# A change to a kernel

A Trainium2 kernel in Tile for eight cores. Each change is traced through the code before it is run; then its result is given, and at the end why.

## The reference

~~~python
import numpy as np
import jax
import jax.numpy as jnp
def _softmax(x, axis=-1):
    return jax.nn.softmax(x, axis=axis)
def _gelu(x):
    return jax.nn.gelu(x, approximate=True)
def _silu(x):
    return jax.nn.silu(x)
def _sigmoid(x):
    return jax.nn.sigmoid(x)
def _layernorm(x, axis=-1, eps=1e-5):
    m = jnp.mean(x, axis=axis, keepdims=True)
    v = jnp.var(x, axis=axis, keepdims=True)
    return (x - m) / jnp.sqrt(v + eps)
def _scatter_add(tgt, idx, src, axis=0):
    return tgt.at[idx].add(src)
def _segment_sum(src, seg, n):
    return jax.ops.segment_sum(src, seg, n)
kernel_name = 'mk_adj_preln_d2_adj_512_4bbcff'
def setup_float32(seed: int = 0):
    np.random.seed(seed)
    _w = jnp.asarray
    def _rec_inputs():
        import jax
        import jax.numpy as jnp
        _gk = jax.random.key(0)
        x = -0.0003929 + 0.9999 * jax.random.normal(jax.random.fold_in(_gk, 1), (128, 128, 512), jnp.float32)
        _w = (1.0 + jnp.arange(128, dtype=jnp.float32)) ** -0.5
        _w = _w / _w.mean()
        _pij = jnp.clip(0.0625 * _w[:, None] * _w[None, :], 0.0, 1.0)
        _a = jax.random.uniform(jax.random.fold_in(_gk, 2), (128, 128)) < _pij
        _a = jnp.logical_or(_a, jnp.eye(128, dtype=bool))
        _af = _a.astype(jnp.float32)
        _af = _af * jax.random.uniform(jax.random.fold_in(_gk, 3), (128, 128), jnp.float32, 0.05, 1)
        adj = _af
        return x, adj
    x, adj = _rec_inputs()
    def _L0_gnn_setup():
        import jax, jax.numpy as jnp
        import numpy as np
        B, N, D, O = (8, 4096, 512, 512)
        key = jax.random.key(0)
        k1, k2, k3, k4 = jax.random.split(key, 4)
        x = jax.random.normal(k1, (B, N, D), dtype=jnp.float32)
        adj = jax.random.uniform(k2, (N, N), dtype=jnp.float32)
        weight = jax.random.normal(k3, (D, O), dtype=jnp.float32) * 0.02
        bias = jax.random.normal(k4, (O,), dtype=jnp.float32) * 0.02
        return {'x': x, 'adj': adj, 'weight': weight, 'bias': bias}
    _L0_gnn_all = _L0_gnn_setup()
    _L0_gnn_in = {k: v for k, v in _L0_gnn_all.items() if k in ('weight', 'bias', )}
    del _L0_gnn_all
    def _L1_gnn_setup():
        import jax, jax.numpy as jnp
        import numpy as np
        B, N, D, H = (16, 1025, 512, 8)
        LN_EPS = 1e-05
        def _make_mask(key, n):
            n_proto = n - 1
            adj = jax.random.bernoulli(key, 0.03, (n_proto, n_proto)).astype(jnp.float32)
            adj = jnp.clip(adj + adj.T + jnp.eye(n_proto, dtype=jnp.float32), 0.0, 1.0)
            mask = jnp.zeros((n, n), dtype=jnp.float32)
            mask = mask.at[0, :].set(1.0).at[:, 0].set(1.0)
            mask = mask.at[1:, 1:].set(adj)
            return mask
        key = jax.random.key(0)
        ks = jax.random.split(key, 7)
        s = 1.0 / np.sqrt(D)
        return {'x': jax.random.normal(ks[0], (B, N, D), dtype=jnp.float32), 'w_qkv': jax.random.uniform(ks[1], (D, 3 * D), dtype=jnp.float32, minval=-s, maxval=s), 'w_proj': jax.random.uniform(ks[2], (D, D), dtype=jnp.float32, minval=-s, maxval=s), 'b_proj': jnp.zeros((D,), dtype=jnp.float32), 'ln_gamma': jnp.ones((D,), dtype=jnp.float32), 'ln_beta': jnp.zeros((D,), dtype=jnp.float32), 'attn_mask': _make_mask(ks[3], N)}
    _L1_gnn_all = _L1_gnn_setup()
    _L1_gnn_in = {k: v for k, v in _L1_gnn_all.items() if k in ('w_qkv', 'w_proj', 'b_proj', 'ln_gamma', 'ln_beta', )}
    del _L1_gnn_all
    return {
        "x": x,
        "adj": adj,
        "L0_gnn_weight": _L0_gnn_in["weight"],
        "L0_gnn_bias": _L0_gnn_in["bias"],
        "L1_gnn_w_qkv": _L1_gnn_in["w_qkv"],
        "L1_gnn_w_proj": _L1_gnn_in["w_proj"],
        "L1_gnn_b_proj": _L1_gnn_in["b_proj"],
        "L1_gnn_ln_gamma": _L1_gnn_in["ln_gamma"],
        "L1_gnn_ln_beta": _L1_gnn_in["ln_beta"],
    }
def reference_float32(x, adj, L0_gnn_weight, L0_gnn_bias, L1_gnn_w_qkv, L1_gnn_w_proj, L1_gnn_b_proj, L1_gnn_ln_gamma, L1_gnn_ln_beta):
    import jax
    import jax.numpy as jnp
    def _L0_gnn_ref(x, adj, weight, bias):
        import jax, jax.numpy as jnp
        import numpy as np
        B, N, D, O = (8, 4096, 512, 512)
        y = jnp.einsum('nm,bmd->bnd', adj, x)
        out = jnp.einsum('bnd,do->bno', y, weight) + bias
        return out
    def _L1_gnn_ref(x, w_qkv, w_proj, b_proj, ln_gamma, ln_beta, attn_mask):
        import jax, jax.numpy as jnp
        import numpy as np
        B, N, D, H = (16, 1025, 512, 8)
        LN_EPS = 1e-05
        def _make_mask(key, n):
            n_proto = n - 1
            adj = jax.random.bernoulli(key, 0.03, (n_proto, n_proto)).astype(jnp.float32)
            adj = jnp.clip(adj + adj.T + jnp.eye(n_proto, dtype=jnp.float32), 0.0, 1.0)
            mask = jnp.zeros((n, n), dtype=jnp.float32)
            mask = mask.at[0, :].set(1.0).at[:, 0].set(1.0)
            mask = mask.at[1:, 1:].set(adj)
            return mask
        b, n, d = x.shape
        hd = d // H
        scale = hd ** (-0.5)
        qkv = (x @ w_qkv).reshape(b, n, 3, H, hd).transpose(2, 0, 3, 1, 4)
        q, k, v = (qkv[0], qkv[1], qkv[2])
        attn = jnp.einsum('bhnd,bhmd->bhnm', q, k) * scale
        attn = jnp.where(attn_mask[None, None] == 0, -jnp.inf, attn)
        attn = jax.nn.softmax(attn, axis=-1)
        o = jnp.einsum('bhnm,bhmd->bhnd', attn, v).transpose(0, 2, 1, 3).reshape(b, n, d)
        o = o @ w_proj + b_proj
        mu = jnp.mean(o, axis=-1, keepdims=True)
        var = jnp.mean(jnp.square(o - mu), axis=-1, keepdims=True)
        ln = (o - mu) * jax.lax.rsqrt(var + LN_EPS) * ln_gamma + ln_beta
        return o + ln
    h = jnp.maximum(_layernorm(x, axis=-1), 0.0)
    x = x + _L0_gnn_ref(h, adj, L0_gnn_weight, L0_gnn_bias)
    h = jnp.maximum(_layernorm(x, axis=-1), 0.0)
    x = x + _L1_gnn_ref(h, L1_gnn_w_qkv, L1_gnn_w_proj, L1_gnn_b_proj, L1_gnn_ln_gamma, L1_gnn_ln_beta, adj)
    return x
def setup_inputs():
    return {k: jnp.asarray(v).astype(jnp.bfloat16) for k, v in setup_float32(0).items()}
def reference(**inputs):
    out = reference_float32(**{k: v.astype(jnp.float32) for k, v in inputs.items()})
    return jax.tree.map(lambda v: v.astype(jnp.bfloat16), out)
~~~

## The kernel

This version passes the check below. Lines that stand in the diff are not repeated here, as marked.

~~~python
import concourse.bass as bass
import concourse.libnrt as libnrt
from concourse import mybir
from concourse.masks import make_identity
F32 = mybir.dt.float32
BF = mybir.dt.bfloat16
AF = mybir.ActivationFunctionType
OP = mybir.AluOpType
AX = mybir.AxisListType
ET = mybir.EngineType
NB = 16
N = 128
D = 512
H = 8
NEG = -1.0e30
# ... lines 16 to 80 stand in the diff
def _route(arm):
    rank = arm.logical % 8
    base = int(arm) - int(arm) % 8
    root = next(k for k in range(base, base + 8) if libnrt.ArmIdentity(k, n=ARMS).logical % 8 == 0)
    mask = libnrt.get_dma_mask_from_physical(int(arm) % 128, root % 128)
    return rank, root % 8, arm.pa.rid, mask
def kernel(tc, ins, outs):
    nc = tc.nc
    x, adj = ins["x"], ins["adj"]
    out = outs[0]
    out_v = out.rearrange("(r b) n d -> b r n d", r=8)
    from contextlib import ExitStack
    with ExitStack() as es:
# ... lines 94 to 99 stand in the diff
        ps_o = es.enter_context(tc.psum_pool(name="ps_o", bufs=1))
        engs = {"A": nc.scalar, "D": nc.vector, "P": nc.gpsimd}
        adj_sb = const.tile([N, N], BF, name="adj_sb")
        nc.scalar.dma_start(out=adj_sb[:], in_=adj[:, :])
        xs = [None] * NB
        def load_x(b, eng):
            t = xin.tile([N, D], BF, name="x_t")
            eng.dma_start(out=t[:], in_=x[b])
            xs[b] = t
# ... lines 109 to 133 stand in the diff
            for k in range(2):
                nc.sync.dma_start(out=wp[j * 64:(j + 1) * 64, 2 * k:2 * k + 2, :], in_=wp_v[j, :, k])
# ... lines 136 to 141 stand in the diff
        ident = const.tile([128, 128], BF, name="ident")
        make_identity(nc, ident[:])
        warm = const.tile([128, 128], BF, name="warm")
        nc.vector.memset(warm[:], 0.0)
        ones = const.tile([1, 128], BF, name="ones")
        nc.vector.memset(ones[:], 1.0)
        mhalf = const.tile([128, 1], F32, name="mhalf")
        nc.vector.memset(mhalf[:], -0.5)
        mask = const.tile([N, N], BF, name="mask")
        vbufs = []
        for i in range(4):
            v = const.tile([N, H, 65], BF, name=f"vb{i}")
            nc.vector.memset(v[:, :, 64:65], 1.0)
            vbufs.append(v)
        adjT = const.tile([N, N], BF, name="adjT")
        gather = nc.dram_tensor("gather", [NB, 7, N, D], BF)
        late = const.tile([N, NL, 7, D], BF, name="late")
        s_ps = ps_s.tile([128, 2, 4, 128], F32, name="s_ps")
        L = [dict() for _ in range(NB)]
# ... lines 161 to 170 stand in the diff
            else:
                engs[e].tensor_copy(out=out, in_=in_)
        def bn(b, key, src, part=""):
            s6 = L[b].get("s6" + key)
            if s6 is None:
                s6 = L[b]["s6" + key] = st.tile([128, 2, 6], F32, name="s6" + key)
            nc.vector.bn_stats(out=s6[:, 1 if part == "b" else 0, :], in_=src)
        def ag(b, key, k=1):
            mv = st.tile([128, 2], F32, name="mv" + key)
            nc.vector.bn_aggr(out=mv[:], in_=L[b]["s6" + key][:, 0:k, :])
            L[b]["mv" + key] = mv
            L[b]["mu" + key] = mv[:, 0:1]
        def ve(b, key, e):
            t = st.tile([128, 1], F32, name="ve" + key)
            engs[e].tensor_scalar(out=t[:], in0=L[b]["mv" + key][:, 1:2], scalar1=EPS, scalar2=None, op0=OP.add)
            L[b]["ve" + key] = t
        def rs(b, key):
            t = st.tile([128, 1], F32, name="rs" + key)
            nc.gpsimd.tensor_tensor(out=t[:], in0=L[b]["ve" + key][:], in1=mhalf[:], op=OP.pow)
            L[b]["rs" + key] = t[:]
        def o_h(b, e):
            h = wB.tile([N, D], BF, name="h")
            nc.vector.tensor_scalar(out=h[:], in0=xs[b][:], scalar1=L[b]["mu1"], scalar2=0.0, op0=OP.subtract, op1=OP.max)
            L[b]["h"] = h
        def o_adjr(b, e):
            adjr = wB.tile([N, N], BF, name="adjr")
            engs[e].tensor_scalar(out=adjr[:], in0=adjT[:], scalar1=L[b]["rs1"], scalar2=1.0, op0=OP.mult, op1=OP.mult)
            L[b]["adjr"] = adjr
        def o_xb(b, e):
            xb = wB.tile([N, D], BF, name="xb")
            engs[e].tensor_tensor(out=xb[:], in0=xs[b][:], in1=b0[:], op=OP.add)
            L[b]["xb"] = xb
        def o_y(b, e):
            h, adjr = L[b]["h"], L[b]["adjr"]
            t = ps.tile([128, D], F32, name="mm")
            for c in range(4):
                nc.tensor.matmul(t[:, c * 128:(c + 1) * 128], lhsT=h[:, c * 128:(c + 1) * 128], rhs=adjr[:], start=True, stop=True)
            L[b]["yp"] = t
        def o_yT(b, e):
# ... lines 210 to 232 stand in the diff
            z = L[b]["z2"]
            t = ps.tile([128, D], BF, name="mm")
            for c in range(4):
                nc.tensor.transpose(t[:, c * 128:(c + 1) * 128], z[:, c * 128:(c + 1) * 128], ident[:])
            L[b]["hTp"] = t
        def o_hT(b, e):
            hT = wB.tile([128, D], BF, name="hT")
            if e == "A":
                nc.scalar.activation(out=hT[:], in_=L[b]["hTp"][:], func=AF.Relu)
            else:
                nc.vector.tensor_scalar(out=hT[:], in0=L[b]["hTp"][:], scalar1=0.0, scalar2=None, op0=OP.max)
            L[b]["hT"] = hT
        def qk(b, i):
            hT = L[b]["hT"]
            t = ps.tile([128, D], F32, name="mm")
            for j in range(4):
                for c in range(4):
                    nc.tensor.matmul(t[:, j * 128:(j + 1) * 128], lhsT=wqkv[i][:, c, j * 128:(j + 1) * 128], rhs=hT[:, c * 128:(c + 1) * 128], start=c == 0, stop=c == 3)
            L[b]["QK"[i]] = t
        def o_qT(b, e):
            o = wB.tile([128, D], BF, name="qT")
            if e == "A":
                nc.scalar.mul(out=o[:], in_=L[b]["Q"][:], mul=0.125)
            else:
                nc.vector.tensor_scalar(out=o[:], in0=L[b]["Q"][:], scalar1=0.125, scalar2=None, op0=OP.mult)
            L[b]["qT"] = o
        def o_kT(b, e):
            o = wB.tile([128, D], BF, name="kT")
            copy(e, o[:], L[b]["K"][:])
            L[b]["kT"] = o
        def o_V(b, e):
            t = ps.tile([128, D], F32, name="mm")
            rows_mm(t[:], L[b]["hT"], wqkv[2], range(4))
            L[b]["vp"] = t
        def o_vb(b, e):
            copy(e, vbufs[b % 4][:, :, 0:64], L[b]["vp"][:].rearrange("p (h d) -> p h d", h=H))
        def o_S(b, e):
            qT, kT = L[b]["qT"], L[b]["kT"]
            if b == 0:
                for e in range(2):
                    nc.tensor.matmul(s_ps[:, e], lhsT=ident[:], rhs=mask[:].unsqueeze(1).to_broadcast([N, 4, N]), start=True, stop=False, skip_group_check=True)
            for j in range(4):
                for e in range(2):
                    nc.tensor.matmul(s_ps[:, e, j, :], lhsT=qT[e * 64:(e + 1) * 64, j * 128:(j + 1) * 128], rhs=kT[e * 64:(e + 1) * 64, j * 128:(j + 1) * 128], start=False, stop=j == 3, skip_group_check=True)
        def o_sd(b, e):
            nc.scalar.copy(out=s_ps[:].rearrange("p e j n -> p (e j) n"), in_=mask[:].unsqueeze(1).to_broadcast([N, 8, N]))
        def js(b, k):
            return (2 * k, 2 * k + 2) if b >= LB else (0, 4)
        def ks(b, k):
            return (k, k + 1) if b >= LB else (0, 2)
        def mx(b, k):
            lo, hi = ks(b, k)
            t = st.tile([128, 2, 4], F32, name=f"negm{k}")
            L[b]["negm", k] = t
            if k == 0:
                L[b]["negm", 1] = t
            nc.vector.tensor_reduce(out=t[:, lo:hi], in_=s_ps[:, lo:hi], axis=AX.X, op=OP.max, negate=True)
        def ex(b, k):
            L[b]["p", k] = wB.tile([128, 4, 128], BF, name=f"p{k}")
            for g in range(4):
                nc.scalar.activation(out=L[b]["p", k][:, g, :], in_=s_ps[:, k, g, :], func=AF.Exp, bias=L[b]["negm", k][:, k, g:g + 1], scale=1.0)
        def tp(b, k):
            if k == 0 or b >= LB:
                t = ps.tile([128, 8, 128], BF, name="mm")
                L[b]["pTp0"] = L[b].get("pTp0", t)
                L[b]["pTp1"] = t
            for g in range(4):
                nc.tensor.transpose(L[b][f"pTp{k}"][:, k * 4 + g, :], L[b]["p", k][:, g, :], ident[:])
        def pT(b, k, e):
            if b >= LB:
                L[b]["pT", k] = t = wB.tile([128, 4, 128], BF, name=f"pTs{k}")
                copy(e, t[:], L[b][f"pTp{k}"][:, k * 4:k * 4 + 4, :])
            else:
                t = wB.tile([128, 8, 128], BF, name="pT")
                copy(e, t[:], L[b]["pTp0"][:])
                L[b]["pT", 0], L[b]["pT", 1] = t[:, 0:4, :], t[:, 4:8, :]
        def av(b, k):
            if k == 0:
                o = ps_o.tile([128, 2, 512], F32, name="o_ps")
                L[b]["ov"] = o[:, :, 0:260].rearrange("p k (g f) -> p k g f", f=65)
            v = vbufs[b % 4]
            for g in range(4):
                nc.tensor.matmul(L[b]["ov"][:, k, g, :], lhsT=L[b]["pT", k][:, g, :], rhs=v[:, 2 * g + k, :], start=True, stop=True)
        def rec(b, k):
            lo, hi = ks(b, k)
            L[b]["r", k] = r = st.tile([128, 2, 4], F32, name=f"r{k}")
            nc.vector.reciprocal(out=r[:, lo:hi], in_=L[b]["ov"][:, lo:hi, :, 64])
        def on(b, k):
            lo, hi = ks(b, k)
            L[b]["on", k] = wB.tile([128, D], BF, name=f"on{k}")
            nc.vector.tensor_tensor(out=L[b]["on", k][:].rearrange("p (k g f) -> p k g f", k=2, f=64)[:, lo:hi], in0=L[b]["ov"][:, lo:hi, :, 0:64],
                                    in1=L[b]["r", k][:, lo:hi].unsqueeze(3).to_broadcast([128, hi - lo, 4, 64]), op=OP.mult)
        def tro(b, k):
            lo, hi = js(b, k)
            L[b]["oTp", k] = ps.tile([128, D], BF, name="mm")
            for c in range(lo, hi):
                nc.tensor.transpose(L[b]["oTp", k][:, c * 128:(c + 1) * 128], L[b]["on", k][:, c * 128:(c + 1) * 128], ident[:])
        def oT(b, k, e):
            lo, hi = js(b, k)
            L[b]["oT", k] = wB.tile([128, D], BF, name=f"oT{k}")
            copy(e, L[b]["oT", k][:, lo * 128:hi * 128], L[b]["oTp", k][:, lo * 128:hi * 128])
        def o_pr0(b, e):
            if b < LB:
                t = ps.tile([128, D], F32, name="mm")
                rows_mm(t[:], L[b]["oT", 0], wp, range(4))
                L[b]["pr"] = [t[:]]
            else:
                L[b]["pr"] = []
# ... lines 341 to 359 stand in the diff
            L[b]["w"] = w
        def o_z3(b, e):
            z = wB.tile([N, D], BF, name="z3")
            nc.vector.tensor_scalar(out=z[:], in0=L[b]["ob"][:], scalar1=L[b]["mu3"], scalar2=L[b]["rs3"], op0=OP.subtract, op1=OP.mult)
# ... lines 364 to 374 stand in the diff
            def send(b, e):
                ot = L[b]["ot"]
                first = not sent
                sent.append(b)
                for arm in tc.SwitchCoreId([ET.Pool, ET.SP], n=ARMS):
                    rank, pid, rid, mask_ = _route(arm)
                    if rank == 0:
                        base = int(arm) - int(arm) % 8
                        inc = 0
                        if first:
                            cc.wait_entry_barrier(synchronizes=[])
                        for k in range(base, base + 8):
                            if k != int(arm):
                                inc += libnrt.get_dma_mask_from_physical(k % 128, int(arm) % 128).bit_count()
                        nc.sync.dma_start(out=out_v[b, 0], in_=ot[:])
                        if b < NB - NL:
                            cc.wait_inc(cc.sems[b], inc, acquire=[gather[b]])
                            nc.sync.dma_start(out=out_v[b, 1:8], in_=gather[b])
                        else:
                            cc.wait_inc(cc.sems[b], inc, acquire=[late[:, b - NB + NL]])
                            nc.sync.dma_start(out=out_v[b, 1:8].rearrange("r n d -> n r d"), in_=late[:, b - NB + NL])
                    else:
# ... lines 397 to 408 stand in the diff
            for k in "123":
# ... lines 410 to 442 stand in the diff
~~~

## The check

Each version is built for the chip and then run in the instruction-level simulator with its race detector on. The run must end, and the outputs must be finite and agree with the reference within bounds. A version can fail by a data race, a semaphore race, a deadlock, NaN or inf, wrong values, a read of memory that it has not written, or a refusal by the build. The simulator fills memory that was never written with NaN and refuses most reads of bytes that still belong to an earlier tile. Tile gives a tile its slot at its first write; tiles of one tag take their slots in the order in which the code first writes them, while other ready work may be reordered; a deadlock over slots is found when the kernel is built.

## Change 1, to the kernel above

~~~diff
--- before.py
+++ after.py
@@ -16,65 +16,66 @@
 EPS = 1e-5
 ARMS = 256
 NL = 2
+F = 4
 LB = 14
 ORDER = """
-    bn1.0.D ag1.0.D ve1.0.D h.0.D rs1.0.P bn1.1.D adjr.0.P xb.0.D xb.1.D y.0.E ag1.1.D ve1.1.D h.1.D yT.0.A rs1.1.P
-    bn1.2.D o1.0.E adjr.1.P bn1.3.D xb.2.P ag1.2.D xb.3.D y.1.E x1.0.D yT.1.A ve1.2.D h.2.D x1b.0.P o1.1.E bn2.0.D ag1.3.D
-    ag2.0.D h.3.D rs1.2.P x1.1.D adjr.2.D ve1.3.D bn2.1.D y.2.E rs1.3.P yT.2.A x1b.1.D ag2.1.D adjr.3.D ve2.0.D o1.2.E
-    bn1.4.D rs2.0.P ve2.1.D ag1.4.D xb.4.P z2.0.D y.3.E h.4.D trh.0.E x1.2.D yT.3.A rs2.1.P hT.0.D o1.3.E ve1.4.D x1b.2.P
-    bn2.2.D z2.1.D K.0.E ag2.2.D x1.3.D rs1.4.P bn1.5.D trh.1.E x1b.3.P V.0.E kT.0.D hT.1.D xb.5.P Q.0.E adjr.4.D vb.0.D
-    ve2.2.D bn1.6.D K.1.E rs2.2.P qT.0.A bn2.3.D xb.6.P S.0.E z2.2.D kT.1.D y.4.E trh.2.E yT.4.A V.1.E ag2.3.D mx0.0.D
-    o1.4.E hT.2.D vb.1.A ve2.3.D bn1.7.D ex0.0.A rs2.3.P K.2.E ag1.5.D x1.4.D xb.7.P ex1.0.A h.5.D tp0.0.E ve1.5.D z2.3.D
-    Q.1.E rs1.5.P bn2.4.D kT.2.A adjr.5.P bn1.8.D sd.1.A tp1.0.E y.5.E qT.1.D xb.8.P trh.3.E yT.5.A pT0.0.D S.1.E hT.3.A
-    ag2.4.D ag1.6.D o1.5.E bn1.9.D h.6.D mx0.1.D K.3.E x1.5.D av0.0.E ex0.1.A av1.0.E V.2.E rec0.0.D ve1.6.D xb.9.P
-    ve2.4.D on0.0.D kT.3.A tp0.1.E bn2.5.D ex1.1.A tro0.0.E rs2.4.P Q.2.E vb.2.D rs1.6.P oT0.0.A ag2.5.D z2.4.D tp1.1.E
-    sd.2.A adjr.6.D Q.3.E ve2.5.D ag1.7.D bn1.10.D rs2.5.P h.7.D pT0.1.A ve1.7.D z2.5.D rs1.7.P ag1.8.D bn1.11.D qT.3.A
-    y.6.E h.8.D pr0.0.E qT.2.A adjr.7.D ve1.8.D ag1.9.D yT.6.A bn1.12.D rs1.8.P S.2.E h.9.D adjr.8.P ob0.0.D av0.1.E
-    av1.1.E y.7.E rec0.1.D y.8.E bn3a.0.D yT.7.A trh.4.E o1.6.E yT.8.A on0.1.D hT.4.A ag3.0.D mx0.2.D tro0.1.E K.4.E
-    oT0.1.A x1.6.D ex0.2.A pr0.1.E ve3.0.D w.0.D rs3.0.P ve1.9.D xb.10.D kT.4.A rs1.9.P trh.5.E bn2.6.D ex1.2.A tp0.2.E
-    x1b.4.P o1.7.E z3.0.D ob0.1.D hT.5.A zg.0.P ag2.6.D tp1.2.E ag1.10.D sd.3.A bn3a.1.D K.5.E x1.7.D adjr.9.P pT0.2.A
-    S.3.E ag3.1.D w.1.P h.10.D ve3.1.D y.9.E fin.0.D kT.5.A mx0.3.D o1.8.E yT.9.A rs3.1.P send.0.P av0.2.E z3.1.D av1.2.E
-    x1b.5.P ex0.3.A Q.4.E x1.8.D zg.1.D xb.11.P V.3.E ex1.3.A rec0.2.D ve2.6.D ve1.10.D on0.2.D bn1.14.D qT.4.A rs2.6.P
-    o1.9.E sd.4.A vb.3.D rs1.10.P fin.1.P tro0.2.E z2.6.D tp0.3.E x1.9.D oT0.2.A S.4.E bn2.7.D tp1.3.E adjr.10.P pr0.2.E
-    send.1.P pT0.3.D xb.12.P ag2.7.D mx0.4.D y.10.E av0.3.E av1.3.E yT.10.A trh.6.E Q.5.E ob0.2.D ex0.4.A hT.6.D w.2.P
-    V.4.E bn3a.2.D qT.5.A rec0.3.D ex1.4.A ag3.2.D ve2.7.D K.6.E on0.3.D x1b.6.P ve3.2.D bn2.8.D vb.4.A tro0.3.E rs3.2.P
-    kT.6.A bn2.9.D o1.10.E rs2.7.P sd.5.A z3.2.D ag2.8.D ag2.9.D zg.2.P tp0.4.E z2.7.D tp1.4.E oT0.3.A x1.10.D S.5.E
-    pT0.4.A ve2.8.D trh.7.E ve2.9.D xb.14.P bn1.13.D pr0.3.E hT.7.D mx0.5.D rs2.8.P K.7.E rs2.9.P ob0.3.D fin.2.P ex0.5.A
-    av0.4.E av1.4.E Q.6.E z2.8.D bn3a.3.D kT.7.A w.3.P trh.8.E rec0.4.D ex1.5.A ag3.3.D z2.9.D V.5.E hT.8.D send.2.P
-    ve3.3.D on0.4.D x1b.7.P qT.6.A K.8.E vb.5.D sd.6.A rs3.3.P ag1.14.D ag1.11.D trh.9.E bn2.10.D kT.8.A tro0.4.E xb.13.P
-    S.6.E z3.3.D hT.9.A ag2.10.D tp0.5.E h.14.D oT0.4.A tp1.5.E h.11.D zg.3.P K.9.E mx0.6.D pr0.4.E fin.3.P pT0.5.D kT.9.A
-    ex0.6.A ve1.11.D ve2.10.D bn1.15.D av0.5.E rs2.10.P av1.5.E Q.7.E ob0.4.D send.3.P ex1.6.A rs1.11.P rec0.5.D bn3a.4.D
-    V.6.E w.4.P qT.7.D sd.7.A tp0.6.E ag3.4.D on0.5.D tp1.6.E Q.8.E ve3.4.D pT0.6.A vb.6.D rs3.4.P adjr.11.D x1b.8.D S.7.E
-    qT.8.A z3.4.D av0.6.E av1.6.E z2.10.D y.11.E zg.4.P mx0.7.D tro0.5.E yT.11.A trh.10.E V.7.E oT0.5.A fin.4.P rec0.6.D
-    hT.10.A ag1.15.D ag1.12.D on0.6.D pr0.5.E ex0.7.A h.15.D send.4.P h.12.D ve1.12.D ag1.13.D K.10.E vb.7.A ve1.14.D
-    rs1.12.P ve1.15.D h.13.D ob0.5.D ex1.7.A rs1.14.P o1.11.E adjr.12.D rs1.15.P bn3a.5.D sd.8.A w.5.P kT.10.D y.12.E
-    tro0.6.E ag3.5.D x1.11.D yT.12.A tp0.7.E adjr.14.P S.8.E oT0.6.A adjr.15.P ve3.5.D x1b.9.D tp1.7.E rs3.5.P ve1.13.D
-    mx0.8.D o1.12.E pT0.7.A rs1.13.P xb.15.P pr0.6.E z3.5.D ex0.8.A x1.12.D zg.5.P adjr.13.D av0.7.E bn2.11.D av1.7.E
-    ex1.8.A y.13.E Q.9.E ob0.6.D fin.5.P yT.13.A ag2.11.D rec0.7.D bn3a.6.D V.8.E sd.9.A on0.7.D send.5.P o1.13.E qT.9.A
-    ag3.6.D w.6.D ve3.6.D vb.8.A ve2.11.D x1b.10.P bn2.12.D S.9.E x1.13.D tro0.7.E rs3.6.P tp0.8.E ag2.12.D oT0.7.A
-    mx0.9.D tp1.8.E rs2.11.P Q.10.E pT0.8.D ex0.9.A pr0.7.E z3.6.D qT.10.D zg.6.P ex1.9.A av0.8.E av1.8.E ob0.7.D V.9.E
-    rec0.8.D bn3a.7.D fin.6.P sd.10.A tp0.9.E on0.8.D tp1.9.E y.14.E vb.9.A V.10.E ag3.7.D send.6.P z2.11.D pT0.9.A
-    ve3.7.D w.7.D rs3.7.P ve2.12.D bn2.13.D S.10.E rs2.12.P yT.14.A av0.9.E z3.7.D av1.9.E trh.11.E ag2.13.D vb.10.D
-    zg.7.P tro0.8.E hT.11.A o1.14.E mx0.10.D oT0.8.A fin.7.P K.11.E x1.14.D ex0.10.A rec0.9.D pr0.8.E z2.12.D send.7.P
-    on0.9.D kT.11.A ex1.10.A x1b.11.D trh.12.E ob0.8.D Q.11.E bn2.14.D hT.12.A tro0.9.E sd.11.A bn3a.8.D K.12.E qT.11.D
-    oT0.9.A tp0.10.E ag2.14.D ag3.8.D kT.12.A w.8.D S.11.E ve3.8.D ve2.14.D x1b.12.P ve2.13.D tp1.10.E mx0.11.D pr0.9.E
-    pT0.10.A rs3.8.P y.15.E ex0.11.A ob0.9.D rs2.13.P av0.10.E av1.10.E Q.12.E rs2.14.P z3.8.D bn3a.9.D yT.15.A zg.8.P
-    V.11.E ex1.11.A rec0.10.D qT.12.D ag3.9.D fin.8.P on0.10.D o1.15.E sd.12.A ve3.9.D vb.11.D rs3.9.P tro0.10.E z2.13.D
-    S.12.E send.8.P oT0.10.A x1.15.D trh.13.E tp0.11.E z3.9.D hT.13.A tp1.11.E mx0.12.D zg.9.P pr0.10.E pT0.11.A bn2.15.D
-    K.13.E ex0.12.A ob0.10.D av0.11.E ag2.15.D av1.11.E ex1.12.A w.9.D w.10.P Q.13.E bn3a.10.D rec0.11.D kT.13.A ag3.10.D
-    V.12.E fin.9.P ve2.15.D on0.11.D qT.13.A ve3.10.D z2.14.D sd.13.A tro0.11.E rs3.10.P vb.12.D trh.14.E tp0.12.E
-    send.9.P oT0.11.A z3.10.D tp1.12.E rs2.15.P S.13.E hT.14.A pT0.12.D zg.10.P pr0.11.E mx0.13.D x1b.13.P K.14.E ob0.11.D
-    ex0.13.A fin.10.P z2.15.D av0.12.E av1.12.E Q.14.E bn3a.11.D ex1.13.A kT.14.D x1b.14.P trh.15.E ag3.11.D V.13.E
-    rec0.12.D qT.14.A ve3.11.D w.11.D sd.14.A on0.12.D rs3.11.P tp0.13.E send.10.P x1b.15.D tp1.13.E hT.15.A z3.11.D
-    tro0.12.E pT0.13.D S.14.E zg.11.P vb.13.A K.15.E oT0.12.A mx0.14.D fin.11.P mx1.14.D ex0.14.A av0.13.E av1.13.E
-    pr0.12.E rec0.13.D on0.13.D kT.15.A send.11.P Q.15.E ex1.14.A ob0.12.D bn3a.12.D w.12.P V.14.E sd.15.A qT.15.D
-    tp0.14.E ag3.12.D vb.14.D S.15.E pT0.14.A tp1.14.E ve3.12.D mx0.15.D rs3.12.P tro0.13.E pT1.14.A av0.14.E V.15.E
-    rec0.14.D oT0.13.A z3.12.D mx1.15.D zg.12.P ex0.15.A av1.14.E pr0.13.E on0.14.D rec1.14.D vb.15.D ex1.15.A fin.12.P
-    tro0.14.E on1.14.D tp0.15.E ob0.13.D tro1.14.E pT0.15.A send.12.P bn3a.13.D oT0.14.A tp1.15.E w.13.P av0.15.E oT1.14.A
-    pr0.14.E rec0.15.D ag3.13.D pT1.15.A on0.15.D pr1.14.E ve3.13.D pr2.14.E rs3.13.P ob0.14.D av1.15.E tro0.15.E ob1.14.D
-    oT0.15.A bn3a.14.D w.14.P pr0.15.E z3.13.D bn3b.14.D zg.13.D ag3.14.D rec1.15.D fin.13.D ve3.14.D on1.15.D send.13.P
-    rs3.14.P tro1.15.E oT1.15.A z3.14.D pr1.15.E zg.14.D pr2.15.E ob0.15.D fin.14.P ob1.15.D bn3a.15.D bn3b.15.D send.14.P
-    w.15.D ag3.15.D ve3.15.D rs3.15.P z3.15.D zg.15.D fin.15.D send.15.P
+    bn1.0.D ag1.0.D ve1.0.D h.0.D rs1.0.P bn1.1.D adjr.0.P pre.0.E ag1.1.D ve1.1.D h.1.D y.0.E rs1.1.P pre.1.E yT.0.D
+    pre.2.E adjr.1.D bn1.2.D o1.0.E bn1.3.D ag1.2.D ag1.3.D bn2.0.D ve1.2.D h.2.D rs1.2.P ag2.0.D ve1.3.D h.3.D rs1.3.P
+    ve2.0.D adjr.2.D rs2.0.P adjr.3.D x1.0.A z2.0.D y.1.E y.2.E yT.1.D yT.2.A x1b.0.D xb.4.P o1.1.E bn1.4.D ag1.4.D o1.2.E
+    ve1.4.D h.4.D rs1.4.P bn2.1.D adjr.4.D x1.1.A ag2.1.D bn2.2.D x1b.1.P trh.0.E ve2.1.D xb.5.D x1.2.A ag2.2.D hT.0.D
+    y.3.E ve2.2.D xb.6.D rs2.1.P Q.0.E yT.3.D rs2.2.P z2.1.D x1b.2.P K.0.E z2.2.D qT.0.D trh.1.E bn1.5.D kT.0.A trh.2.E
+    V.0.E bn1.6.D hT.1.A hT.2.A ag1.5.D bn1.7.D S.0.E vb.0.D Q.1.E mx0.0.D K.1.E qT.1.A ve1.5.D ag1.6.D ex0.0.A ag1.7.D
+    rs1.5.P h.5.D Q.2.E ve1.6.D ve1.7.D h.6.D rs1.6.P kT.1.D adjr.5.P ex1.0.A y.4.E adjr.6.D rs1.7.P h.7.D pre.3.E qT.2.D
+    yT.4.A K.2.E adjr.7.D bn1.8.D sd.1.A bn1.9.D V.1.E kT.2.A ag1.8.D bn1.10.D S.1.E vb.1.D tp0.0.E tp1.0.E mx0.1.D o1.3.E
+    pT0.0.A ve1.8.D ag1.9.D ex0.1.A ag1.10.D rs1.8.P bn2.3.D av0.0.E av1.0.E adjr.8.P rec0.0.D ag2.3.D ve1.9.D x1.3.A
+    on0.0.D ex1.1.A ve2.3.D xb.7.P y.5.E h.8.D tro0.0.E ve1.10.D bn1.11.D V.2.E oT0.0.A h.9.D rs2.3.P ag1.11.D sd.2.A
+    bn1.12.D pr0.0.E x1b.3.P vb.2.D yT.5.A z2.3.D S.2.E rs1.9.P ob0.0.D trh.3.E tp0.1.E mx0.2.D hT.3.A tp1.1.E w.0.P y.6.E
+    pT0.1.A o1.4.E bn3a.0.D rs1.10.P ex0.2.A K.3.E ve1.11.D adjr.9.P ag1.12.D ag3.0.D x1.4.D yT.6.A ve3.0.D h.10.D Q.3.E
+    rs3.0.P bn2.4.D kT.3.A xb.8.P ex1.2.A z3.0.D av0.1.E ag2.4.D av1.1.E ve1.12.D bn1.13.D V.3.E zg.0.P qT.3.A rec0.1.D
+    ve2.4.D ag1.13.D on0.1.D sd.3.A tp0.2.E tp1.2.E rs2.4.P ve1.13.D bn1.14.D y.7.E tro0.1.E vb.3.A x1b.4.P S.3.E fin.0.D
+    oT0.1.A pT0.2.D o1.5.E yT.7.A send.0.P mx0.3.D rs1.11.P pr0.1.E adjr.10.P z2.4.D rs1.12.P ex0.3.A x1.5.D av0.2.E
+    av1.2.E trh.4.E rec0.2.D y.8.E ob0.1.D xb.9.P hT.4.A o1.6.E ex1.3.A on0.2.D w.1.P K.4.E bn3a.1.D yT.8.A bn2.5.D sd.4.A
+    x1b.5.P Q.4.E ag3.1.D x1.6.D kT.4.A ag2.5.D ve3.1.D tp0.3.E bn2.6.D rs3.1.P qT.4.A tp1.3.E V.4.E ve2.5.D xb.10.D
+    pT0.3.A rs2.5.P z3.1.D ag2.6.D adjr.12.D zg.1.P S.4.E ve2.6.D z2.5.D vb.4.A h.11.D av0.3.E av1.3.E mx0.4.D tro0.2.E
+    trh.5.E fin.1.P oT0.2.A y.9.E o1.7.E rec0.3.D hT.5.D ex0.4.A on0.3.D send.1.P pr0.2.E rs2.6.P yT.9.D ex1.4.A x1b.6.P
+    z2.6.D K.5.E ob0.2.D sd.5.A x1.7.D w.2.P Q.5.E bn3a.2.D kT.5.A bn2.7.D x1b.7.P tp0.4.E qT.5.A tp1.4.E V.5.E ag3.2.D
+    xb.11.D pT0.4.A ve3.2.D ag2.7.D h.12.D rs3.2.P ve2.7.D h.13.D S.5.E rs2.7.P vb.5.D av0.4.E av1.4.E adjr.11.P tro0.3.E
+    z3.2.D trh.6.E rec0.4.D oT0.3.A y.10.E mx0.5.D zg.2.P o1.8.E on0.4.D fin.2.P ex0.5.A pr0.3.E hT.6.D z2.7.D K.6.E
+    ex1.5.A yT.10.D send.2.P rs1.13.P ob0.3.D Q.6.E sd.6.A x1.8.D w.3.P bn3a.3.D tp0.5.E kT.6.A tp1.5.E bn2.8.D x1b.8.P
+    qT.6.A V.6.E pT0.5.A ag3.3.D xb.12.D ve3.3.D ag2.8.D S.6.E ag1.14.D rs3.3.P bn1.15.D vb.6.A tro0.4.E adjr.13.P z3.3.D
+    av0.5.E av1.5.E oT0.4.A trh.7.E ve2.8.D mx0.6.D zg.3.P y.11.E o1.9.E yT.11.A rec0.5.D rs2.8.P hT.7.D ex0.6.A pr0.4.E
+    fin.3.D on0.5.D send.3.P ex1.6.A K.7.E z2.8.D ob0.4.D x1.9.D sd.7.A Q.7.E w.4.D x1b.9.P bn3a.4.D tp0.6.E qT.7.A
+    tp1.6.E kT.7.D V.7.E pT0.6.A ag3.4.D bn2.9.D S.7.E vb.7.A ve3.4.D xb.13.D rs3.4.P av0.6.E av1.6.E ag2.9.D mx0.7.D
+    tro0.5.E trh.8.E oT0.5.A y.12.E o1.10.E hT.8.A z3.4.D ex0.7.A rec0.6.D ve2.9.D zg.4.P yT.12.D pr0.5.E on0.6.D ex1.7.A
+    fin.4.P x1.10.D K.8.E ob0.5.D sd.8.A Q.8.E send.4.P bn2.10.D rs2.9.P kT.8.A w.5.D x1b.10.P tp0.7.E bn3a.5.D qT.8.A
+    tp1.7.E V.8.E ag2.10.D pT0.7.A z2.9.D xb.14.P ag3.5.D ve2.10.D h.14.D ve3.5.D S.8.E ve1.14.D ag1.15.D vb.8.D av0.7.E
+    rs3.5.P av1.7.E tro0.6.E mx0.8.D trh.9.E rs1.14.P oT0.6.A y.13.E o1.11.E rs2.10.P hT.9.A z3.5.D ex0.8.A rec0.7.D
+    zg.5.D pr0.6.E on0.7.D fin.5.P yT.13.A z2.10.D K.9.E ex1.8.A adjr.14.D ob0.6.D x1.11.D w.6.P Q.9.E sd.9.A bn3a.6.D
+    bn2.11.D send.5.P tp0.8.E kT.9.A tp1.8.E xb.15.P V.9.E ag3.6.D qT.9.D ve3.6.D ag2.11.D pT0.8.D rs3.6.P S.9.E vb.9.A
+    ve2.11.D tro0.7.E x1b.11.D rs2.11.P av0.8.E z3.6.D av1.8.E oT0.7.A trh.10.E rec0.8.D y.14.E mx0.9.D zg.6.P hT.10.A
+    o1.12.E on0.8.D fin.6.P ex0.9.A pr0.7.E z2.11.D yT.14.D K.10.E ex1.9.A send.6.P ob0.7.D x1.12.D Q.10.E w.7.P sd.10.A
+    bn3a.7.D tp0.9.E kT.10.A bn2.12.D x1b.12.P tp1.9.E V.10.E qT.10.A ag3.7.D pT0.9.D ve3.7.D ag2.12.D h.15.D S.10.E
+    rs3.7.P vb.10.A ve2.12.D ve1.15.D av0.9.E rs1.15.P av1.9.E mx0.10.D tro0.8.E trh.11.E rs2.12.P oT0.8.A o1.13.E
+    adjr.15.P hT.11.A z3.7.D rec0.9.D ex0.10.A z2.12.D zg.7.P pr0.8.E on0.9.D x1.13.D ex1.10.A K.11.E fin.7.D ob0.8.D
+    send.7.P Q.11.E sd.11.A bn2.13.D w.8.P bn3a.8.D kT.11.A tp0.10.E tp1.10.E qT.11.A ag2.13.D V.11.E x1b.13.P ag3.8.D
+    pT0.10.D ve3.8.D ve2.13.D S.11.E rs3.8.P vb.11.D av0.10.E av1.10.E rs2.13.P tro0.9.E z3.8.D trh.12.E rec0.10.D oT0.9.A
+    mx0.11.D zg.8.P y.15.E o1.14.E hT.12.A on0.10.D fin.8.P ex0.11.A pr0.9.E yT.15.D z2.13.D K.12.E ex1.11.A send.8.P
+    ob0.9.D x1.14.D Q.12.E sd.12.A w.9.D x1b.14.P bn3a.9.D tp0.11.E kT.12.A tp1.11.E bn2.14.D qT.12.A V.12.E pT0.11.A
+    ag3.9.D ag2.14.D ve3.9.D ve2.14.D rs3.9.P S.12.E vb.12.D rs2.14.P tro0.10.E av0.11.E z3.9.D av1.11.E oT0.10.A trh.13.E
+    mx0.12.D zg.9.P o1.15.E hT.13.A rec0.11.D pr0.10.E z2.14.D ex0.12.A fin.9.P on0.11.D x1.15.D K.13.E ex1.12.A send.9.P
+    ob0.10.D x1b.15.P Q.13.E bn2.15.D sd.13.A w.10.D tp0.12.E bn3a.10.D qT.13.A tp1.12.E V.13.E kT.13.D ag3.10.D ag2.15.D
+    pT0.12.D S.13.E vb.13.A tro0.11.E ve3.10.D ve2.15.D mx0.13.D rs3.10.P av0.12.E av1.12.E oT0.11.A trh.14.E rs2.15.P
+    hT.14.A pr0.11.E z3.10.D ex0.13.A rec0.12.D z2.15.D zg.10.P on0.12.D Q.14.E ex1.13.A ob0.11.D fin.10.P tp0.13.E
+    qT.14.D K.14.E sd.14.A bn3a.11.D w.11.P tp1.13.E kT.14.D tro0.12.E pT0.13.A trh.15.E send.10.P ag3.11.D S.14.E hT.15.D
+    ve3.11.D oT0.12.A Q.15.E rs3.11.P mx0.14.D z3.11.D ex0.14.A mx1.14.D pr0.12.E zg.11.P qT.15.D ex1.14.A av0.13.E
+    av1.13.E ob0.12.D K.15.E fin.11.P rec0.13.D bn3a.12.D sd.15.A V.14.E w.12.P on0.13.D kT.15.A ag3.12.D ve3.12.D
+    tro0.13.E send.11.P vb.14.D S.15.E rs3.12.P oT0.13.A tp0.14.E mx0.15.D tp1.14.E pr0.13.E z3.12.D ex0.15.A pT0.14.D
+    zg.12.D V.15.E ob0.13.D pT1.14.A fin.12.P mx1.15.D av0.14.E av1.14.E vb.15.A tp0.15.E rec0.14.D w.13.P bn3a.13.D
+    ex1.15.A on0.14.D ag3.13.D send.12.P rec1.14.D tro0.14.E ve3.13.D pT0.15.A on1.14.D tp1.15.E rs3.13.P oT0.14.D
+    tro1.14.E pT1.15.A av0.15.E z3.13.D pr0.14.E oT1.14.A rec0.15.D zg.13.D on0.15.D pr1.14.E pr2.14.E fin.13.D av1.15.E
+    tro0.15.E bn3a.14.D send.13.P oT0.15.A bn3b.14.D ob0.14.A rec1.15.D ag3.14.D ob1.14.A on1.15.D pr0.15.E ve3.14.D
+    w.14.D rs3.14.P zg.14.D tro1.15.E oT1.15.A fin.14.D pr1.15.E pr2.15.E bn3a.15.D send.14.P bn3b.15.D ob0.15.A ag3.15.D
+    ob1.15.A ve3.15.D rs3.15.P w.15.D zg.15.D fin.15.D send.15.P
 """
 def input_shard_spec():
     return {"x": (("core_a", "core_b", "hbm"), None, None)}
@@ -94,6 +95,7 @@
         const = es.enter_context(tc.sbuf_pool(name="const", bufs=1))
         xin = es.enter_context(tc.sbuf_pool(name="xin", bufs=NB))
         wB = es.enter_context(tc.sbuf_pool(name="wB", bufs=4))
+        w6 = es.enter_context(tc.sbuf_pool(name="w6", bufs=6))
         st = es.enter_context(tc.sbuf_pool(name="st", bufs=8))
         ps = es.enter_context(tc.psum_pool(name="ps", bufs=4))
         ps_s = es.enter_context(tc.psum_pool(name="ps_s", bufs=1))
@@ -109,25 +111,25 @@
         load_x(0, nc.sync)
         w_sb = const.tile([128, 4, D], BF, name="w_sb")
         row_keys = ["L0_gnn_bias", "L1_gnn_ln_beta", "L1_gnn_b_proj", "L1_gnn_ln_gamma"]
-        rows1 = [const.tile([1, D], BF, name=f"row1_{i}") for i in range(2)]
+        rows1 = {i: const.tile([1, D], BF, name=f"row1_{i}") for i in (0, 2)}
         rows = [const.tile([128, D], BF, name=f"row_{i}") for i in range(4)]
+        def load_row1(i):
+            nc.sync.dma_start(out=rows1[i][:], in_=ins[row_keys[i]][:].unsqueeze(0))
         def load_row(i):
-            src = ins[row_keys[i]][:].unsqueeze(0)
-            if i < 2:
-                nc.sync.dma_start(out=rows1[i][:], in_=src)
-            else:
-                nc.sync.dma_start(out=rows[i][:], in_=src.to_broadcast([128, D]))
+            nc.sync.dma_start(out=rows[i][:], in_=ins[row_keys[i]][:].unsqueeze(0).to_broadcast([128, D]))
         wqkv = [const.tile([128, 4, D], BF, name=f"wqkv{i}") for i in range(3)]
         wq_v = ins["L1_gnn_w_qkv"].rearrange("(c p) o -> p c o", p=128)
         wp = const.tile([128, 4, D], BF, name="wp")
-        load_row(0)
+        load_row1(0)
         load_x(1, nc.sync)
         nc.sync.dma_start(out=w_sb[:], in_=ins["L0_gnn_weight"].rearrange("(c p) o -> p c o", p=128))
-        load_row(1)
         load_x(2, nc.sync)
         load_x(3, nc.sync)
         for i in range(3):
             nc.sync.dma_start(out=wqkv[i][:], in_=wq_v[:, :, i * D:(i + 1) * D])
+            if i == 1:
+                load_row(0)
+        load_row(1)
         load_x(4, nc.sync)
         wp_v = ins["L1_gnn_w_proj"].rearrange("(c j k d) o -> j d k c o", j=2, k=2, d=64)
         for j in range(2):
@@ -136,6 +138,7 @@
         load_x(5, nc.sync)
         load_row(2)
         load_row(3)
+        load_row1(2)
         for b in range(6, NB):
             load_x(b, nc.sync)
         b0, bet, bp, gam = rows
@@ -161,10 +164,6 @@
         def warm_pe(k):
             for _ in range(k):
                 nc.tensor.matmul(s_ps[:, 0], lhsT=warm[:], rhs=warm[:].unsqueeze(1).to_broadcast([128, 4, 128]), start=True, stop=True)
-        def bcast_row(i, eng):
-            t = ps.tile([128, D], F32, name="mm")
-            nc.tensor.matmul(t[:], lhsT=ones[:], rhs=rows1[i][:], start=True, stop=True)
-            copy(eng, rows[i][:], t[:])
         def copy(e, out, in_):
             if e == "A":
                 nc.scalar.copy(out=out, in_=in_)
@@ -210,23 +209,31 @@
             yT = wB.tile([128, D], BF, name="yT")
             copy(e, yT[:], L[b]["yp"][:])
             L[b]["yT"] = yT
-        def rows_mm(out, lhsT, w, cs, lo=0, hi=D):
+        def rows_mm(out, lhsT, w, cs, lo=0, hi=D, first=True):
             for c in cs:
-                nc.tensor.matmul(out, lhsT=lhsT[:, c * 128:(c + 1) * 128], rhs=w[:, c, lo:hi], start=c == 0, stop=c == 3)
+                nc.tensor.matmul(out, lhsT=lhsT[:, c * 128:(c + 1) * 128], rhs=w[:, c, lo:hi], start=first and c == 0, stop=c == 3)
+        def o_pre(b, e):
+            t = ps.tile([128, D], F32, name="mm")
+            nc.tensor.matmul(t[:], lhsT=ident[:], rhs=xs[b][:], start=True, stop=False)
+            nc.tensor.matmul(t[:], lhsT=ones[:], rhs=rows1[0][:], start=False, stop=False)
+            L[b]["o1"] = t
         def o_o1(b, e):
-            t = ps.tile([128, D], F32, name="mm")
-            rows_mm(t[:], L[b]["yT"], w_sb, range(4))
-            L[b]["o1"] = t
+            if b >= F:
+                L[b]["o1"] = ps.tile([128, D], F32, name="mm")
+            rows_mm(L[b]["o1"][:], L[b]["yT"], w_sb, range(4), first=b >= F)
         def o_x1(b, e):
-            x1 = wB.tile([N, D], BF, name="x1")
-            nc.vector.tensor_tensor(out=x1[:], in0=L[b]["o1"][:], in1=L[b]["xb"][:], op=OP.add)
+            x1 = w6.tile([N, D], BF, name="x1")
+            if b < F:
+                copy(e, x1[:], L[b]["o1"][:])
+            else:
+                nc.vector.tensor_tensor(out=x1[:], in0=L[b]["o1"][:], in1=L[b]["xb"][:], op=OP.add)
             L[b]["x1"] = x1
         def o_z2(b, e):
             z = wB.tile([N, D], BF, name="z2")
             nc.vector.tensor_scalar(out=z[:], in0=L[b]["x1"][:], scalar1=L[b]["mu2"], scalar2=L[b]["rs2"], op0=OP.subtract, op1=OP.mult)
             L[b]["z2"] = z
         def o_x1b(b, e):
-            t = wB.tile([N, D], BF, name="x1b")
+            t = w6.tile([N, D], BF, name="x1b")
             engs[e].tensor_tensor(out=t[:], in0=L[b]["x1"][:], in1=bet[:], op=OP.add)
             L[b]["x1b"] = t
         def o_trh(b, e):
@@ -341,19 +348,22 @@
                 for k in range(2):
                     t = ps.tile([128, D], F32, name="mm")
                     L[b]["pr"].append(t[:, 0:256])
-                    rows_mm(L[b]["pr"][k], L[b]["oT", 0], wp, (0, 1), k * 256, k * 256 + 256)
+                    nc.tensor.matmul(L[b]["pr"][k], lhsT=ones[:], rhs=rows1[2][:, k * 256:k * 256 + 256], start=True, stop=False)
+                    rows_mm(L[b]["pr"][k], L[b]["oT", 0], wp, (0, 1), k * 256, k * 256 + 256, first=False)
         def pr(b, k):
             rows_mm(L[b]["pr"][k], L[b]["oT", 1], wp, (2, 3), k * 256, k * 256 + 256)
         def half(b, k):
             return (k * 256, k * 256 + 256) if b >= LB else (0, D)
-        def o_ob(b, k):
+        def o_ob(b, k, e):
             lo, hi = half(b, k)
             if k == 0:
                 L[b]["ob"] = wB.tile([N, D], BF, name="ob")
-            nc.vector.tensor_tensor(out=L[b]["ob"][:, lo:hi], in0=L[b]["pr"][k], in1=bp[:, lo:hi], op=OP.add)
+            if b >= LB:
+                copy(e, L[b]["ob"][:, lo:hi], L[b]["pr"][k])
+            else:
+                nc.vector.tensor_tensor(out=L[b]["ob"][:], in0=L[b]["pr"][0], in1=bp[:], op=OP.add)
         def bn3(b, k):
-            lo, hi = half(b, k)
-            bn(b, "3", L[b]["ob"][:, lo:hi], "ab"[k])
+            bn(b, "3", L[b]["pr"][k] if b >= LB else L[b]["ob"][:], "ab"[k])
         def o_w(b, e):
             w = wB.tile([N, D], BF, name="w")
             engs[e].tensor_tensor(out=w[:], in0=L[b]["ob"][:], in1=L[b]["x1b"][:], op=OP.add)
@@ -364,11 +374,18 @@
             L[b]["z3"] = z
         def o_zg(b, e):
             zg = wB.tile([N, D], BF, name="zg")
+            if b >= LB:
+                nc.vector.scalar_tensor_tensor(out=zg[:], in0=L[b]["ob"][:], scalar=L[b]["mu3"], in1=gam[:], op0=OP.subtract, op1=OP.mult)
+                L[b]["zg"] = zg
+                return
             engs[e].tensor_tensor(out=zg[:], in0=L[b]["z3"][:], in1=gam[:], op=OP.mult)
             L[b]["zg"] = zg
         def o_fin(b, e):
             ot = wB.tile([N, D], BF, name="ot")
-            engs[e].tensor_tensor(out=ot[:], in0=L[b]["zg"][:], in1=L[b]["w"][:], op=OP.add)
+            if b >= LB:
+                nc.vector.scalar_tensor_tensor(out=ot[:], in0=L[b]["zg"][:], scalar=L[b]["rs3"], in1=L[b]["w"][:], op0=OP.mult, op1=OP.add)
+            else:
+                engs[e].tensor_tensor(out=ot[:], in0=L[b]["zg"][:], in1=L[b]["w"][:], op=OP.add)
             L[b]["ot"] = ot
         with tc.collective(replica_groups=[list(range(8))], shared_outs=[gather[:, :, :, :], late[:]], sems=NB) as cc:
             sent = []
@@ -397,12 +414,12 @@
                         dst = gather[b, rank - 1] if b < NB - NL else late[:, b - NB + NL, rank - 1]
                         cc.remote_dma(dst, ot[:], remote_sem=cc.sems[b], pid=pid, routing_id=rid, dma_engine_mask=mask_)
             OPS = {
-                "bn1": lambda b, e: bn(b, "1", xs[b][:]), "bn2": lambda b, e: bn(b, "2", L[b]["x1"][:]),
+                "bn1": lambda b, e: bn(b, "1", xs[b][:]), "bn2": lambda b, e: bn(b, "2", L[b]["o1"][:] if b < F else L[b]["x1"][:]),
                 "bn3a": lambda b, e: bn3(b, 0), "bn3b": lambda b, e: bn3(b, 1),
                 "ag1": lambda b, e: ag(b, "1"), "ag2": lambda b, e: ag(b, "2"), "ag3": lambda b, e: ag(b, "3", 2 if b >= LB else 1),
                 "Q": lambda b, e: qk(b, 0), "K": lambda b, e: qk(b, 1),
                 "pr1": lambda b, e: pr(b, 0), "pr2": lambda b, e: pr(b, 1), "pr0": o_pr0,
-                "h": o_h, "adjr": o_adjr, "xb": o_xb, "y": o_y, "yT": o_yT, "o1": o_o1, "x1": o_x1, "z2": o_z2, "x1b": o_x1b,
+                "h": o_h, "adjr": o_adjr, "xb": o_xb, "y": o_y, "pre": o_pre, "yT": o_yT, "o1": o_o1, "x1": o_x1, "z2": o_z2, "x1b": o_x1b,
                 "trh": o_trh, "hT": o_hT, "qT": o_qT, "kT": o_kT, "V": o_V, "vb": o_vb, "sd": o_sd, "S": o_S, "w": o_w,
                 "z3": o_z3, "zg": o_zg, "fin": o_fin, "send": send,
             }
@@ -410,33 +427,22 @@
                 OPS["ve" + k] = lambda b, e, k=k: ve(b, k, e)
                 OPS["rs" + k] = lambda b, e, k=k: rs(b, k)
             for k in range(2):
-                for f, nm in ((mx, "mx"), (ex, "ex"), (tp, "tp"), (av, "av"), (rec, "rec"), (on, "on"), (tro, "tro"), (o_ob, "ob")):
+                for f, nm in ((mx, "mx"), (ex, "ex"), (tp, "tp"), (av, "av"), (rec, "rec"), (on, "on"), (tro, "tro")):
                     OPS[nm + str(k)] = lambda b, e, f=f, k=k: f(b, k)
-                for f, nm in ((pT, "pT"), (oT, "oT")):
+                for f, nm in ((pT, "pT"), (oT, "oT"), (o_ob, "ob")):
                     OPS[nm + str(k)] = lambda b, e, f=f, k=k: f(b, k, e)
-            KEEP = {'av0': 2, 'av1': 3, 'tro1': 2}
+            KEEP = {("av0", 15): 2, ("av1", 15): 3, ("tro1", 15): 2, ("o1", 0): 1, ("o1", 1): 2, ("y", 2): 2, ("o1", 2): 2, ("Q", 0): 1}
             with tc.manual_schedule(engines={ET.PE, ET.Activation, ET.DVE, ET.Pool}):
                 warm_pe(5)
                 adjT_ps = ps.tile([128, D], BF, name="mm")
                 nc.tensor.transpose(adjT_ps[:, 0:N], adj_sb[:], ident[:])
                 nc.scalar.copy(out=adjT[:], in_=adjT_ps[:, 0:N])
-                bcast_row(0, "A")
                 warm_pe(3)
                 for tok in ORDER.split():
                     name, b, e = tok.split(".")
                     b = int(b)
-                    if name == "y" and b == 0:
-                        warm_pe(0)
-                    if name == "o1" and b == 0:
-                        warm_pe(1)
-                    if name == "trh" and b == 0:
-                        warm_pe(0)
-                    if name == "Q" and b == 0:
-                        warm_pe(0)
-                    if b == NB - 1 and name in KEEP:
-                        warm_pe(KEEP[name])
+                    if (name, b) in KEEP:
+                        warm_pe(KEEP[name, b])
                     OPS[name](b, e)
                     if name == "h" and b == 1:
                         nc.vector.tensor_scalar(out=mask[:], in0=adj_sb[:], scalar1=0.0, scalar2=NEG, op0=OP.is_equal, op1=OP.mult)
-                    if name == "yT" and b == 0:
-                        bcast_row(1, "A")
~~~

### Trace

1. Hunks in order.
 - `ORDER` is rewritten and `F = 4` added. This alters slot order for several tags, `mm`, `h` and `adjr` among them, and adds `pre.0` to `pre.3`.
 - Pool `w6` (bufs 6) takes tags `x1` and `x1b`.
 - `rows1` becomes a dict with keys 0 and 2. All four `rows` are now filled by broadcast DMA, and `bcast_row` goes.
 - `rows_mm` gains `first`. `o_pre` opens a PSUM group with x and bias, and `o_o1` continues it for b<4.
 - `o_x1` copies for b<4.
 - `o_pr0` seeds b_proj for b>=14, `o_ob` copies there, and `bn3` reads PSUM.
 - `o_zg` and `o_fin` use `scalar_tensor_tensor` for b>=14.
 - `bn2` reads PSUM for b<4.
 - `KEEP` is keyed by (name, b), and the warm-up calls move.

2. Names and bytes. Key 0 is `L0_gnn_bias` and key 2 is `L1_gnn_b_proj`. `load_row1(0)` and `load_row1(2)` fill exactly the tiles the new matmuls read, `rhs=rows1[0][:]` and `rhs=rows1[2][:, k * 256:k * 256 + 256]`. `load_row(0)` runs inside the wqkv loop at i==1, then rows 1, 2 and 3 follow, so `b0, bet, bp, gam` all have a writer. `adjT` is copied before the order starts, and `ones` and `ident` are written earlier. Nothing is read unwritten.

3. Is the accumulation for b<4 right? `o_pre` issues `start=True, stop=False` with ident and xs (K=128, M=128, 512 fp32 columns, one bank), then `start=False` with ones (K=1). After that `rows_mm(..., first=b >= F)` gives `start=first and c == 0`, which is False for c=0..3, with stop at c=3. The Trainium skill (PSUM) says a first matmul clears the bits of its bank over the quadrants written and later matmuls add where bits are set. M=128 covers all four quadrants in both, and each open group owns its slot, so no other start falls in that bank. The result is x + bias + y·W, which is x1. For b>=4, `L[b]["o1"]` is a fresh tile and first is True. The arithmetic holds.

4. The same for b>=14. The two `t` tiles each get ones × b_proj with start, then c=0,1 with `first=False`, then `pr` with c=2,3, whose start is `c == 0` = False. `tro1`, `oT1`, `pr1` and `pr2` come between, in other slots. Each `pr` is pr + b_proj, so `ob` by copy equals o. `bn3` passes "a" or "b", filling s6 rows 0 and 1, and `ag3` aggregates 2. `zg` = (ob − mu)·gam, and `fin` = zg·rs3 + w with w = ob + x1 + beta. That equals the reference. z3 is absent from the order for 14 and 15, and `o_zg` returns before reading it.

5. Operand legality. `scalar_tensor_tensor` runs on VectorE with SBUF tensors and [128,1] fp32 scalars, all starting at partition 0, so the cross-quadrant hang condition is not met. `bn_stats` has one PSUM input. The copies from PSUM name A or D (`x1.0.A`, `ob0.14.A`, `yT.3.D`). Tokens with P are xb, x1b, w, adjr, zg, fin and rs, all in SBUF. No GpSimd operand lies in PSUM.

6. Can two readers of a PSUM bank collide? `bn2.0.D` and `x1.0.A` both read o1, and `bn3a.14.D` and `ob0.14.A` both read pr. ScalarE and VectorE reads of one bank do collide by the PSUM page, but Tile serialises a same-bank pair of engines within one tensor. No race follows.

7. Slots of `mm` (4), taken strictly: it is enough if tile n has tile n−4 released earlier in the order, and "needs" below means this test. Opening: adjT, pre0, y0, pre1, pre2 (needs adjT, copied), y1 (needs pre0: `bn2.0` and `x1.0.A` stand before `y.1`), y2 (needs y0: `yT.0`), trh0 (needs pre1: `bn2.1`, `x1.1.A` before), y3 (needs pre2: `bn2.2`, `x1.2.A` before), Q0 (y1), K0 (y2), trh1 (trh0: `hT.0`), trh2 (y3: `yT.3`), V0 (Q0: `qT.0`), Q1 (K0: `kT.0`), K1 (trh1), Q2 (trh2), y4 (V0: `vb.0`), pre3 (Q1: `qT.1`), K2 (K1: `kT.1`), V1 (Q2: `qT.2`), tp.0 (y4: `yT.4`), y5 (pre3: `x1.3.A` stands before `y.5`). No cycle.

8. Middle: o1.7 needs V4 (`vb.4`), pr0.2 needs tro0.2 (`oT0.2`), K.5 needs trh5 (`hT.5`), Q.5 needs y9 (`yT.9`), tp0.4 needs o1.7 (`x1.7`), V.5 needs pr0.2 (`ob0.2`). All precede.

9. End: tro0.11 needs K13 (`kT.13.D` just before), Q15 needs tp.13 (`pT0.13`), V14 needs trh15 (`hT.15`), tp1.14 needs K15 (`kT.15`), V15 needs tro0.13 (`oT0.13`), tro0.14 needs tp1.14 (`pT1.14`). The two pr0.14 tiles need tp0.15 (`pT0.15`) and tro0.14 (`oT0.14.D`). The pr0.15 pair needs tro1.14 (`oT1.14`) and the first pr0.14 half, whose readers `bn3a.14.D` and `ob0.14.A` stand before. tro1.15 needs the second half (`bn3b.14.D`, `ob1.14.A`). All precede.

10. `ps_o` (1): av0.b needs on of b−1. The last trip: `on1.14.D` stands before `av0.15`. A middle one: `on0.4` before `av0.5`. Closed.

11. SBUF tags. h.7 needs y.3, and h.15 needs y.11; both come earlier. adjr.12 is now written before adjr.11, so by the same test adjr.12 needs adjr.7 released (y.7 done), adjr.11 needs adjr.8 (y.8 done), and adjr.15 needs adjr.12 (y.12 done). xb starts at 4: xb.8 needs `x1.4.D`, before it. x1b (6): x1b.6 needs w.0, x1b.15 needs w.9, both before. Order violation was suspected for rs1 (8): rs1.13 needs adjr.5 and rs1.15 needs adjr.7, already issued. mv1.15 needs h.7, issued. w.15 needs fin.11, issued.

12. Scores buffer. `sd.b` must follow `ex1.(b-1)`: sd.1 follows ex1.0, sd.9 follows ex1.8, sd.15 follows ex1.14. `s_ps` bits are set by `S.0` with start=True, and later S accumulate over the copied mask. Do the moved `warm_pe` calls disturb that? They write `s_ps[:, 0]` at o1.0, o1.1, y.2, o1.2 and Q.0, all before S.0, then at av0.15, av1.15 and tro1.15, after ex1.15 has read the bank. No score is lost.

13. Producers named before use: x1.0 before z2.0, rs2.2 before z2.2, kT.2 and qT.2 before S.2, vb.15 before av0.15, x1b.13 before w.13. `vb.4` writes `vbufs[0]` after av1.0. `pr0` at 14 creates the list before pr1 and pr2. No KeyError shows.

14. Collective. `send` runs 0 to 15 in order and its printed lines are untouched; the left-out remote branch is unchanged. `fin` reuses an `ot` slot four back, whose send stands earlier. SBUF growth is a few KiB.

15. Weighing: no fault was found. The riskiest new access is the group opened by `pre` and held across other matmuls until o1, for values and for slots. `start=first and c == 0` closes the values, and `x1.0.A` before `y.1.E` closes the slots. What is left is an unseen builder rule on the new operands. The forecast is a pass.

Verdict before the run: it passes the check (chance of passing: 87 in 100).

### Result

The version passed the check.

## Why change 1 passed

A near version gave wrong values:

~~~text
AssertionError: relative error 4.096966e-02 > 2e-2
assert 0.04096966386814879 < 0.02
~~~

From that version to this one:

~~~diff
--- before.py
+++ after.py
@@ -432,5 +432,5 @@
                 for f, nm in ((pT, "pT"), (oT, "oT"), (o_ob, "ob")):
                     OPS[nm + str(k)] = lambda b, e, f=f, k=k: f(b, k, e)
-            KEEP = {("av0", 15): 2, ("av1", 15): 3, ("tro1", 15): 2, ("o1", 0): 1, ("o1", 1): 2, ("y", 2): 2, ("o1", 2): 2, ("o1", 3): 1, ("Q", 0): 1}
+            KEEP = {("av0", 15): 2, ("av1", 15): 3, ("tro1", 15): 2, ("o1", 0): 1, ("o1", 1): 2, ("y", 2): 2, ("o1", 2): 2, ("Q", 0): 1}
             with tc.manual_schedule(engines={ET.PE, ET.Activation, ET.DVE, ET.Pool}):
                 warm_pe(5)
~~~

The place that the near version breaks is the score bank. `warm_pe` writes zeros with `start=True` into `s_ps[:, 0]`, which real scores share. The passing `KEEP` fires only at o1.0, o1.1, y.2, o1.2 and Q.0, all before S.0, and at av0.15, av1.15 and tro1.15, all after ex0.15.

The near version differs only by `("o1", 3): 1`. `ORDER` has `S.1.E vb.1.D tp0.0.E tp1.0.E mx0.1.D o1.3.E pT0.0.A ve1.8.D ag1.9.D ex0.1.A`. The extra matmul therefore lands after `mx0.1` took the row maxima and before `ex0.1` reads the scores. The Trainium skill's PSUM page says a `first_mm` matmul overwrites. `ex0.1` then computes exp(0 − max) in every column, masked ones included: uniform attention in four of eight heads of b=1, on each core.

The accesses stay ordered, so the result is finite and wrong: `relative error 4.096966e-02 > 2e-2`. The message names no site, but this one entry is the whole difference. `sd.2` refills the bank, so later items are likely untouched.

The deciding rule, no warm-up between sd.b (S.0 for b = 0), which puts the mask into the bank, and the ex0.b that reads it, comes from the code.

On a chip. No chip run of this version is shown, and a pass in the simulator leaves that open.

The trace in hindsight. Step 12 decided it, placing every `KEEP` warm-up outside the live scores. Its "after ex1.15 has read the bank" names the wrong reader: ex1.15 reads `s_ps[:, 1]`, while the warm-up's bank is read by ex0.15, which is earlier, so the closing holds.

Step 4: "tro1, oT1, pr1 and pr2 come between, in other slots" is false. pr1 and pr2 write the `pr` tiles themselves, and tro1.14 precedes pr0.14.

Step 5: "Tokens with P are xb, x1b, w, adjr, zg, fin and rs" omits the send tokens, also marked P.

The pass settles step 15's doubt about builder rules on the new operands. Step 14 calls the remote branch left out, but its two lines, `dst = ...` and `cc.remote_dma(...)`, stand in the diff as unchanged context.

To carry over. When dummy matmuls share a PSUM bank with live data, place each call in the issue order and check that none falls between the bank's producer and its last reader.
